# A change to a kernel

A Trainium2 kernel in raw Bass. Each change is traced through the code before it is run; then its result is given, and at the end why.

## The inputs

From the reference program:

~~~python
kernel_name = 'mk_flamingo_gated_d1_seqx_r8_f2f428'
~~~

The reference program's inputs, by name, type and shape:

~~~text
x: float32 [4, 256, 256]
itok_BxS_13_99985: int32 [4, 256]
ctx_2048: float32 [4, 256, 256]
g_xattn: float32 [1]
g_ffn: float32 [1]
L0_ffn_gamma: float32 [256]
L0_ffn_beta: float32 [256]
L0_ffn_mu: float32 [256, 16, 128]
L0_ffn_scale: float32 [1]
L0_ffn_W1: float32 [16, 256, 64]
L0_ffn_b1: float32 [16, 64]
L0_ffn_W2: float32 [16, 64, 256]
L0_ffn_b2: float32 [16, 256]
~~~

## The kernel

This version passes the check below. Parts that the changes do not touch are left out, as marked.

~~~python
from contextlib import ExitStack
import concourse.bass as bass
from concourse import mybir
F32 = mybir.dt.float32
F32R = mybir.dt.float32r
I32 = mybir.dt.int32
U8 = mybir.dt.uint8
BF16 = mybir.dt.bfloat16
ALU = mybir.AluOpType
ACT = mybir.ActivationFunctionType
AX = mybir.AxisListType
P = 128
VOCAB = 12500
LN_EPS = 1e-5
L2_EPS = 1e-12
def is_first(b):
    return isinstance(b, int) and b == 0
def nth(b, per_batch, j):
    return b * per_batch + (j + 1)
def flamingo_kernel(nc, x, ids, ctx, g_xattn, g_ffn, gamma, beta, mu, scale, W1, b1, W2, b2, out):
    B, N, D = x.shape
    E, F, _ = ctx.shape
    _, E2, S = mu.shape
    H = W1.shape[2]
    NT = N // P
    DK = D // P
    ES = E2 * S
    EH = E2 * H
    CW = 512
    NCH = ES // CW
    EPC = CW // S
    NG = E2 // 2
    PER_EXPERT = VOCAB // E
    assert (NT, DK, S, 2 * H, F, E, EPC) == (2, 2, P, P, D, 4, 4)
    es = ExitStack()
    with es:
        def sb(name, shape, dt=F32):
            return es.enter_context(nc.sbuf_tensor(name, shape, dt))
        def sem(name):
            return es.enter_context(nc.semaphore(name))
        x_all = sb("x_all", [P, B * NT, D])
        xc = sb("xc", [P, NT, D])
        hT_hi = sb("hT_hi", [P, DK * N], F32R)
        hT_lo = sb("hT_lo", [P, DK * N], F32R)
        ctxT_hi = sb("ctxT_hi", [P, DK, E * F], F32R)
        ctxT_lo = sb("ctxT_lo", [P, DK, E * F], F32R)
# ... lines 47 to 54 stand in the diff
        mu_lo = sb("mu_lo", [P, DK, ES], F32R)
        w1_hi = sb("w1_hi", [P, DK, EH], F32R)
        w1_lo = sb("w1_lo", [P, DK, EH], F32R)
        w2_hi = sb("w2_hi", [P, NG, D], F32R)
        w2_lo = sb("w2_lo", [P, NG, D], F32R)
        b1_bc = sb("b1_bc", [P, EH])
        b2_pad = sb("b2_pad", [P, D])
        gam = sb("gam", [P, D])
        bet = sb("bet", [P, D])
        ident = sb("ident", [P, P])
        G = sb("G", [P, NT, EH])
        lg = sb("lg", [P, NT, ES])
        dT = sb("dT", [P, 2, EPC, N])
        disp = sb("disp", [P, 2, NT, CW])
        cT_hi = sb("cT_hi", [P, 4, 2, N], F32R)
        cT_lo = sb("cT_lo", [P, 4, 2, N], F32R)
        hid = sb("hid", [P, 2, CW])
        h_hi = sb("h_hi", [P, NG, 4, H], F32R)
        h_lo = sb("h_lo", [P, NG, 4, H], F32R)
        qT_hi = sb("qT_hi", [P, 2, 2 * N], F32R)
        qT_lo = sb("qT_lo", [P, 2, 2 * N], F32R)
        esum = sb("esum", [P, (NT - 1) * E2 + P])
        esum_tiles = esum[:, 0:NT * E2].rearrange("p (t e) -> p t e", e=E2)
# ... lines 78 to 84 stand in the diff
            part = columns[:, taken[0]:taken[0] + n]
            taken[0] += n
            return part if len(shape) == 1 else part.rearrange("p (a b) -> p a b", b=shape[1])
        gates = cols(3)
# ... lines 89 to 94 stand in the diff
        mx, nmax_n = cols(NT, NCH), cols(NT)
        per_slot = cols(3, E2)
        nmax_s, Z_s, rZ_s = (per_slot[:, i, :] for i in range(3))
        Z_n = cols(3, NT)
        def as_f32(ap):
            return ap.bitcast(F32)
        ctx_raw = dT[:, :, :, :].rearrange("p a b c -> p (a b c)").rearrange("p (k d) -> p k d", d=D)
        w1_raw = G
        mu_sq = dT[:, :, :, :].rearrange("p a b c -> p (a b c)").rearrange("p (k c) -> p k c", k=DK)
        mu_raw = lg
# ... lines 105 to 126 stand in the diff
        (ac_warm, ac_w1, ac_w2, ac_ctx, ac_tg, ac_sq, ac_mu, ac_var1, ac_hT, ac_silu, ac_act, ac_var2, ac_ssq, ac_xT, ac_exp1,
         ac_disp, ac_G, ac_exp2, ac_gelu, ac_h, ac_cT, ac_Q, ac_sT) = map(
# ... lines 129 to 138 stand in the diff
        def token_tile(b, nt):
            return x_all[:, bass.ds(b * NT + nt, 1), :].rearrange("p a d -> p (a d)")
        def used(ring_bank, n=CW):
            return bank[ring_bank][:, 0:n]
        block = es.enter_context(nc.Block())
        @block.sync
        def _(sp):
            def load_x(b, done):
                sp.dma_start(x_all[:, b * NT:(b + 1) * NT, :],
                             x[b].rearrange("(t p) d -> p t d", p=P)).then_inc(done, 16)
# ... lines 149 to 159 stand in the diff
                sp.dma_start(w1_raw[:, k, :].rearrange("p (e h) -> p e h", h=H),
# ... lines 161 to 171 stand in the diff
                             x_all[:, bass.ds(b * NT, NT), :]).then_inc(stored, 16)
            sp.wait_ge(stored, 16 * B)
        @block.gpsimd
        def _(pool):
            pool.memset(ident[:, :], 0.0).then_inc(pl_zero, 1)
            pool.wait_ge(pl_zero, 1)
            pool.affine_select(out=ident[:, :], in_=ident[:, :], compare_op=ALU.not_equal, fill=1.0, base=0,
                               pattern=[[-1, P]], channel_multiplier=1).then_inc(pl_ident, 1)
            for tile, value in ((c_eps, LN_EPS), (c_1eps, 1.0 + LN_EPS), (c_eps2, LN_EPS * LN_EPS),
                                (c_mhalf, -0.5), (ones, 1.0), (esum[:, :], 0.0), (b2_pad[:, :], 0.0)):
                pool.memset(tile, value).then_inc(pl_const, 1)
            pool.wait_ge(pl_const, 7)
            def rstd1_step(a):
                pool.wait_ge(ac_var1, nth(a, NT, NT - 1))
# ... lines 186 to 197 stand in the diff
                pool.wait_ge(pl_rstd2, nth(a, 3, 0))
                pool.tensor_tensor(rstd2[:, 1, :], rstd2[:, 0, :], c_eps2[:, :], ALU.add).then_inc(pl_rstd2, 1)
                pool.wait_ge(pl_rstd2, nth(a, 3, 1))
                pool.tensor_tensor(rstd2[:, 2, :], rstd2[:, 1, :], c_mhalf[:, 0:NT], ALU.pow).then_inc(pl_rstd2, 1)
            def rnorm_step(a):
                pool.wait_ge(dv_ssg, a + 1)
                pool.tensor_tensor(rnorm[:, 0, :], ssg[:, :], c_mhalf[:, 0:NT], ALU.pow).then_inc(pl_rn, 1)
                pool.wait_ge(pl_rn, nth(a, 2, 0))
                if is_first(a):
                    pool.wait_ge(pl_scale, NT)
                pool.tensor_tensor(rnorm[:, 1, :], rnorm[:, 0, :], scale2[:, :], ALU.mult).then_inc(pl_rn, 1)
            def hidden_bias(b, q):
                pool.wait_ge(dv_hs, nth(b, 2, q))
                part = hid[:, q, :]
                pool.tensor_tensor(part, part, b1_bc[:, q * CW:(q + 1) * CW], ALU.add).then_inc(pl_hb, 1)
            def mu_r_step(c):
                part = slice(c * EPC, (c + 1) * EPC)
                pool.wait_ge(dv_mu_ss, c + 1)
                pool.tensor_tensor(mu_ss[:, 1, part], mu_ss[:, 0, part], c_mhalf[:, 0:EPC], ALU.pow).then_inc(pl_mu_r, 1)
                pool.wait_ge(pl_mu_r, c + 1)
                if c >= 2:
                    pool.wait_ge(pe_mu_bc, c - 1)
                pool.tensor_tensor(hid[:, c % 2, :].rearrange("p (j s) -> p j s", s=P),
                                   ident[:, :].unsqueeze(1).to_broadcast([P, EPC, P]),
                                   mu_ss[:, 1, part].unsqueeze(2).to_broadcast([P, EPC, P]), ALU.mult).then_inc(pl_diag, 1)
            def w1_lo_step(k):
                pool.wait_ge(ac_w1, k + 1)
                pool.tensor_tensor(w1_lo[:, k, :], w1_raw[:, k, :], as_f32(w1_hi[:, k, :]),
                                   ALU.subtract).then_inc(pl_w1, 1)
            def w2_lo_step(j):
                pool.wait_ge(ac_w2, j + 1)
                part = slice(j * NG // 2, (j + 1) * NG // 2)
                pool.tensor_tensor(w2_lo[:, part, :], w2_raw[:, part, :], as_f32(w2_hi[:, part, :]),
                                   ALU.subtract).then_inc(pl_w2, 1)
            rstd1_step(0)
# ... lines 233 to 240 stand in the diff
            mu_r_step(2)
            rnorm_step(0)
            mu_r_step(3)
            def iteration(b, a):
                if is_first(b):
                    for j in range(2):
                        w2_lo_step(j)
                if a is not None:
                    rstd1_step(a)
                if is_first(b):
                    for k in range(DK):
                        w1_lo_step(k)
                    for tile in (h_hi, h_lo):
# ... lines 254 to 266 stand in the diff
            with pool.Fori(1, B - 1) as b:
                iteration(b, b + 1)
            iteration(B - 1, None)
        @block.scalar
        def _(ac):
            def centred_square(a, var, xc_done, signal):
                for nt in range(NT):
# ... lines 274 to 276 left out
                    ac.activation(junk[:, :], xc[:, nt, :], ACT.Square, scale=float(D) ** -0.5,
                                  accum_out=var[:, nt:nt + 1]).then_inc(signal, 1)
            def hT_step(a):
                ac.wait_ge(pe_hT, a + 1)
                ac.wait_ge(pe_u, nth(a, E, -1))
                ac.activation(hT_hi[:, :], used(HT_BANK), ACT.Copy).then_inc(ac_hT, 1)
            def silu_step(a, e):
                ac.wait_ge(pe_u, nth(a, E, e))
                if e >= 2:
                    ac.wait_ge(dv_actlo, nth(a, E, e - 2))
                else:
                    ac.wait_ge(dv_actlo, nth(a, E, -1))
                ac.activation(act[:, e % 2, :], used(U_BANK[e]), ACT.Silu).then_inc(ac_silu, 1)
            def act_hi_step(a, e):
                ac.wait_ge(dv_act, nth(a, E, e))
# ... lines 292 to 301 stand in the diff
                for nt in range(NT):
                    ac.wait_ge(dv_xln, nth(a, NT, nt))
                    if nt:
                        ac.wait_ge(ac_ssq, nth(a, NT, nt - 1))
                    ac.activation(junk[:, :], xc[:, nt, :], ACT.Square,
                                  accum_out=ssq[:, nt:nt + 1]).then_inc(ac_ssq, 1)
            def xT_step(a):
                ac.wait_ge(pe_xT, a + 1)
                ac.activation(xT_hi[:, :], used(XT_BANK), ACT.Copy).then_inc(ac_xT, 1)
            def exp1(b, g):
                c = g // 2
                ac.wait_ge(dv_M1, nth(b, NG, g))
                ac.wait_ge(pe_T2, nth(b, 2 * NCH, 2 * (c - 2) + 1) if c >= 2 else nth(b, 2 * NCH, -1))
                for j in range(2):
                    s = 2 * g + j
                    last = ac.activation(dT[:, c % 2, s % EPC, :], bank[2 + g % 2][:, j * N:(j + 1) * N], ACT.Exp,
                                         bias=nmax_s[:, s:s + 1], accum_out=Z_s[:, s:s + 1])
                last.then_inc(ac_exp1, 1)
            def disp_step(b, c):
                ac.wait_ge(pe_T2, nth(b, 2 * NCH, 2 * c))
                ac.wait_ge(pe_h, nth(b, NCH, c - 2) if c >= 2 else nth(b, NCH, -1))
# ... lines 323 to 332 left out
            def exp2(b, c, nt):
                ac.wait_ge(dv_M2, b + 1)
                ac.wait_ge(pe_T1, nth(b, NG, 2 * c + 1))
                part = lg[:, nt, c * CW:(c + 1) * CW]
# ... lines 337 to 359 left out
            def sq_step(j):
                c, k = j // DK, j % DK
                ac.wait_ge(ld_mu[c], 16)
                if c >= 2:
                    ac.wait_ge(pe_mu_ss, c - 1)
                else:
                    ac.wait_ge(pe_ctxT, E)
                ac.activation(mu_sq[:, k, (c % 2) * CW:(c % 2 + 1) * CW], mu_raw[:, k, c * CW:(c + 1) * CW],
                              ACT.Square).then_inc(ac_sq, 1)
            def mu_hi_step(c, k):
                ac.wait_ge(dv_mun, DK * c + k + 1)
                part = slice(c * CW, (c + 1) * CW)
                ac.activation(mu_hi[:, k, part], mu_raw[:, k, part], ACT.Copy).then_inc(ac_mu, 1)
            def ctx_step(e):
                ac.wait_ge(pe_ctxT, e + 1)
                ac.activation(ctxT_hi[:, :, e * F:(e + 1) * F], used(2 + e % 2).rearrange("p (k f) -> p k f", k=DK),
# ... lines 376 to 379 left out
            def w2_hi_step(j):
                ac.wait_ge(ld_w2, 16)
                part = slice(j * NG // 2, (j + 1) * NG // 2)
                ac.activation(w2_hi[:, part, :], w2_raw[:, part, :], ACT.Copy).then_inc(ac_w2, 1)
            for column, gate in enumerate((g_xattn, g_ffn, scale)):
# ... lines 385 to 411 stand in the diff
            sq_step(6)
            sq_step(7)
            mu_hi_step(0, 0)
# ... lines 415 to 419 left out
            def iteration(b, a):
                if is_first(b):
# ... lines 422 to 427 left out
                if a is not None:
# ... lines 429 to 456 left out
                if a is not None:
                    silu_step(a, 0)
                    silu_step(a, 1)
                    act_hi_step(a, 0)
# ... lines 461 to 469 stand in the diff
                else:
                    gelu_step(b, 0)
                    h_hi_step(b, 0)
# ... lines 473 to 482 left out
                if a is not None:
# ... lines 484 to 494 left out
            with ac.Fori(1, B - 1) as b:
                iteration(b, b + 1)
            iteration(B - 1, None)
        @block.vector
        def _(dv):
            def split_lo(out_lo, whole, hi):
                return dv.tensor_tensor(out_lo, whole, as_f32(hi), ALU.subtract)
            def centre1(a):
                dv.wait_ge(pe_xT, nth(a, 1, -1))
                if is_first(a):
                    dv.wait_ge(ld_x0, 16)
                else:
                    dv.wait_ge(ld_x, 16 * (B - 1))
                for nt in range(NT):
                    dv.tensor_scalar(xc[:, nt, :], token_tile(a, nt), 1.0 / D, None, ALU.mult, ALU.add,
                                     accum_out=mean1[:, nt:nt + 1]).then_inc(dv_mean1, 1)
                for nt in range(NT):
# ... lines 512 to 523 stand in the diff
                for nt in range(NT):
                    dv.tensor_scalar(xc[:, nt, :], xc[:, nt, :], rstd1[:, 1, nt:nt + 1], None,
                                     ALU.mult).then_inc(dv_hn, 1)
            def hT_step(a):
# ... lines 528 to 546 stand in the diff
                    dv.tensor_scalar(xc[:, nt, :], token_tile(a, nt), sum2[:, 1, nt:nt + 1], None,
                                     ALU.add).then_inc(dv_xc2, 1)
            def x_ln_step(a):
                dv.wait_ge(ac_var2, nth(a, NT, NT - 1))
                dv.wait_ge(pl_rstd2, nth(a, 3, 2))
                for nt in range(NT):
                    dv.scalar_tensor_tensor(out=xc[:, nt, :], in0=xc[:, nt, :], scalar=rstd2[:, 2, nt:nt + 1],
                                            in1=gam[:, :], op0=ALU.mult, op1=ALU.mult).then_inc(dv_xg, 1)
                for nt in range(NT):
                    dv.wait_ge(dv_xg, nth(a, NT, nt))
                    dv.tensor_tensor(xc[:, nt, :], xc[:, nt, :], bet[:, :], ALU.add).then_inc(dv_xln, 1)
            def ssg_step(a):
                dv.wait_ge(ac_ssq, nth(a, NT, NT - 1))
                dv.wait_ge(pl_rn, nth(a, 2, -1))
                dv.tensor_scalar(ssg[:, :], ssq[:, :], L2_EPS * L2_EPS, None, ALU.max).then_inc(dv_ssg, 1)
            def xT_step(a):
                dv.wait_ge(ac_xT, a + 1)
                split_lo(xT_lo[:, :], used(XT_BANK), xT_hi[:, :]).then_inc(dv_xT, 1)
            def logits(b, j):
                c, nt = j // 2, j % 2
                dv.wait_ge(pl_rn, nth(b, 2, 1))
# ... lines 568 to 593 left out
            def hidden_scale(b, q):
                dv.wait_ge(dv_rZ, nth(b, 2, q))
                dv.wait_ge(dv_hlo, nth(b, 2, -1))
                dv.wait_ge(pe_h, nth(b, NCH, 2 * q + 1))
                dv.tensor_tensor(hid[:, q, :].rearrange("p (e h) -> p e h", h=H),
                                 used(6 + q).rearrange("p (e h) -> p e h", h=H),
                                 rZ_s[:, 8 * q:8 * q + 8].unsqueeze(2).to_broadcast([P, 8, H]),
                                 ALU.mult).then_inc(dv_hs, 1)
# ... lines 602 to 612 left out
            def Zn_step(b):
# ... lines 614 to 619 left out
                dv.tensor_scalar(Z_n[:, 2, :], Z_n[:, 1, :], tg[:, 1:2], None, ALU.mult).then_inc(dv_Zn, 1)
            def cT_step(b, g):
                dv.wait_ge(ac_cT, nth(b, NG, g))
                split_lo(cT_lo[:, g % 4, :, :].rearrange("p j n -> p (j n)"), used(T3_BANK[g % 4]),
                         cT_hi[:, g % 4, :, :].rearrange("p j n -> p (j n)")).then_inc(dv_cT, 1)
            def Q_step(b, c):
                dv.wait_ge(ac_Q, nth(b, NCH, c))
                split_lo(qT_lo[:, c % 2, :], used(c % 2), qT_hi[:, c % 2, :]).then_inc(dv_Q, 1)
            def final(b):
                dv.wait_ge(dv_Zn, nth(b, 3, 2))
                for nt in range(NT):
                    dv.wait_ge(pe_out, nth(b, NCH * NT, NT * (NCH - 1) + nt))
                    dv.scalar_tensor_tensor(out=token_tile(b, nt), in0=used(6 + nt, D), scalar=Z_n[:, 2, nt:nt + 1],
                                            in1=token_tile(b, nt), op0=ALU.mult, op1=ALU.add).then_inc(dv_fin, 1)
            def mu_lo_step(c, k):
                dv.wait_ge(ac_mu, DK * c + k + 1)
                part = slice(c * CW, (c + 1) * CW)
                split_lo(mu_lo[:, k, part], mu_raw[:, k, part], mu_hi[:, k, part]).then_inc(dv_mu, 1)
            def ctx_lo_step(e):
                dv.wait_ge(ac_ctx, e + 1)
# ... lines 640 to 653 stand in the diff
                part = mu_raw[:, k, c * CW:(c + 1) * CW]
                dv.tensor_tensor(part, used(MU_BC_BANK[c]), part, ALU.mult).then_inc(dv_mun, 1)
            def mu_ss_step(c):
                part = slice(c * EPC, (c + 1) * EPC)
                dv.wait_ge(pe_mu_ss, c + 1)
                dv.tensor_scalar(mu_ss[:, 0, part], bank[MU_SS_BANK][:, part], L2_EPS * L2_EPS, None,
                                 ALU.max).then_inc(dv_mu_ss, 1)
            centre1(0)
            norm1(0)
            ctx_lo_step(0)
# ... lines 664 to 688 stand in the diff
            mu_ss_step(2)
            dv.wait_ge(ld_rows, 32)
            x_ln_step(0)
            mu_ss_step(3)
            mu_lo_step(0, 0)
            mu_lo_step(0, 1)
            xT_step(0)
            ssg_step(0)
            mun_step(1, 0)
            mun_step(1, 1)
            mu_lo_step(1, 0)
            mu_lo_step(1, 1)
            def iteration(b, a):
# ... lines 702 to 726 stand in the diff
                max_s(b, 3)
                disp_step(b, 0)
                if a is not None:
# ... lines 730 to 739 left out
                disp_step(b, 2)
                esum_step(b, 0)
                hidden_scale(b, 0)
# ... lines 743 to 773 stand in the diff
                cT_step(b, 5)
                Q_step(b, 1)
                cT_step(b, 6)
                cT_step(b, 7)
                if a is None:
                    esum_step(b, 3)
                if a is not None:
                    x_ln_step(a)
                Q_step(b, 2)
                if a is not None:
# ... lines 784 to 786 left out
                if a is not None:
# ... lines 788 to 794 left out
        def _(pe):
            def mm(out_ap, lhsT, rhs, start, stop):
                return pe.matmul(out_ap, lhsT, rhs, start=start, stop=stop, skip_group_check=True)
            def mm_split(out_ap, lhs, rhs, start, stop):
                mm(out_ap, lhs[0], rhs[0], start, False)
                mm(out_ap, lhs[0], rhs[1], False, False)
                return mm(out_ap, lhs[1], rhs[0], False, stop)
            def hT_transposes(a):
                pe.wait_ge(pl_ident, 1)
                for nt in range(NT):
                    pe.wait_ge(dv_hn, nth(a, NT, nt))
                    for k in range(DK):
                        last = pe.transpose(bank[HT_BANK][:, k * N + nt * P:k * N + (nt + 1) * P],
                                            xc[:, nt, k * P:(k + 1) * P], ident[:, :])
                last.then_inc(pe_hT, 1)
            def u_step(a, e):
                if e == 0:
                    pe.wait_ge(ac_hT, a + 1)
                    pe.wait_ge(dv_hT, a + 1)
                for f in range(2):
                    for k in range(DK):
                        cols = slice(e * F + f * P, e * F + (f + 1) * P)
                        rows = slice(k * N, (k + 1) * N)
                        last = mm_split(bank[U_BANK[e]][:, f * N:(f + 1) * N],
                                        (ctxT_hi[:, k, cols], ctxT_lo[:, k, cols]),
                                        (hT_hi[:, rows], hT_lo[:, rows]), k == 0, k == DK - 1)
                last.then_inc(pe_u, 1)
# ... lines 822 to 834 stand in the diff
                    pe.wait_ge(dv_xln, nth(a, NT, nt))
                    for k in range(DK):
                        last = pe.transpose(bank[XT_BANK][:, k * N + nt * P:k * N + (nt + 1) * P],
                                            xc[:, nt, k * P:(k + 1) * P], ident[:, :])
                last.then_inc(pe_xT, 1)
            def x_rows(k, nt):
                rows = slice(k * N + nt * P, k * N + (nt + 1) * P)
                return xT_hi[:, rows], xT_lo[:, rows]
            def L_step(b, j):
                c, nt = j // 2, j % 2
                cols = slice(c * CW, (c + 1) * CW)
                if is_first(b):
                    pe.wait_ge(ac_mu, DK * (c + 1))
                    pe.wait_ge(dv_mu, DK * (c + 1))
                if j < 2:
                    pe.wait_ge(ac_xT, b + 1)
                    pe.wait_ge(dv_xT, b + 1)
                    pe.wait_ge(dv_Q, nth(b, NCH, -1))
                else:
                    pe.wait_ge(dv_L, nth(b, 2 * NCH, j - 2))
                for k in range(DK):
                    last = mm_split(used(j % 2), x_rows(k, nt), (mu_hi[:, k, cols], mu_lo[:, k, cols]),
                                    k == 0, k == DK - 1)
                last.then_inc(pe_L, 1)
            def G_step(b, i):
                ch, nt = i // 2, i % 2
                cols = slice(ch * CW, (ch + 1) * CW)
                if i < 2:
                    pe.wait_ge(dv_L, nth(b, 2 * NCH, 6 + i))
                else:
                    pe.wait_ge(ac_G, nth(b, 4, i - 2))
                for k in range(DK):
                    last = mm_split(used(i % 2), x_rows(k, nt), (w1_hi[:, k, cols], w1_lo[:, k, cols]),
                                    k == 0, k == DK - 1)
                last.then_inc(pe_G, 1)
            def T1_step(b, g):
                c = g // 2
                pe.wait_ge(dv_L, nth(b, 2 * NCH, 2 * c + 1))
                if g >= 2:
                    pe.wait_ge(ac_exp1, nth(b, NG, g - 2))
# ... lines 875 to 882 stand in the diff
                        last = pe.transpose(bank[2 + g % 2][:, j * N + nt * P:j * N + (nt + 1) * P],
                                            lg[:, nt, s:s + S], ident[:, :])
                last.then_inc(pe_T1, 1)
            def T2_step(b, c):
                pe.wait_ge(ac_exp1, nth(b, NG, 2 * c + 1))
                for nt in range(NT):
                    if c == 0:
                        pe.wait_ge(dv_cT, nth(b, NG, -1))
                    else:
                        pe.wait_ge((ac_disp, dv_disp)[nt], nth(b, NCH, c - 1))
                    for j in range(EPC):
                        last = pe.transpose(bank[4 + nt][:, j * S:(j + 1) * S],
                                            dT[:, c % 2, j, nt * P:(nt + 1) * P], ident[:, :])
                    last.then_inc(pe_T2, 1)
            def h_step(b, c):
                pe.wait_ge(ac_disp, nth(b, NCH, c))
                pe.wait_ge(dv_disp, nth(b, NCH, c))
                pe.wait_ge(ac_G, nth(b, 4, 2 * (c // 2) + 1))
                pe.wait_ge(dv_fin, nth(b, NT, -1))
                for j in range(EPC):
                    e = c * EPC + j
                    for nt in range(NT):
                        last = mm(bank[6 + c // 2][:, (e % 8) * H:(e % 8 + 1) * H],
# ... lines 906 to 908 left out
            def T3_step(b, a, g):
# ... lines 910 to 918 left out
                for j in range(2):
                    for nt in range(NT):
                        s = (2 * g + j) * S
                        last = pe.transpose(bank[T3_BANK[g % 4]][:, j * N + nt * P:j * N + (nt + 1) * P],
                                            lg[:, nt, s:s + S], ident[:, :])
                last.then_inc(pe_T3, 1)
            def Q_step(b, c):
# ... lines 926 to 930 left out
                for i in range(2):
                    p = 2 * c + i
                    for t in range(2):
                        lhs = [w[:, p, 2 * t:2 * t + 2, :].rearrange("p a h -> p (a h)") for w in (h_hi, h_lo)]
                        last = mm_split(bank[c % 2][:, i * N:(i + 1) * N], lhs,
                                        (cT_hi[:, p % 4, t, :], cT_lo[:, p % 4, t, :]), t == 0, t == 1)
                last.then_inc(pe_Q, 1)
            def sT_transposes(b):
                pe.wait_ge(dv_es, nth(b, NCH, NCH - 1))
                pe.wait_ge(dv_cT, nth(b, NG, 4))
                for nt in range(NT):
                    last = pe.transpose(bank[ST_BANK][:, nt * P:(nt + 1) * P], esum[:, nt * E2:nt * E2 + P], ident[:, :])
                last.then_inc(pe_sT, 1)
            def out_step(b, c):
# ... lines 945 to 948 left out
                for nt in range(NT):
                    if c == NCH - 1:
                        mm(used(6 + nt, D), esumT[:, nt * P:(nt + 1) * P], b2_pad[:, :], False, False)
                    for i in range(2):
                        p = 2 * c + i
                        rows = slice(i * N + nt * P, i * N + (nt + 1) * P)
                        last = mm_split(used(6 + nt, D), (qT_hi[:, c % 2, rows], qT_lo[:, c % 2, rows]),
                                        (w2_hi[:, p, :], w2_lo[:, p, :]), p == 0, p == NG - 1)
                    last.then_inc(pe_out, 1)
            def ctx_transposes(e):
                pe.wait_ge(pl_ident, 1)
                pe.wait_ge(ld_ctx[e], 16)
                if e >= 2:
                    pe.wait_ge(dv_ctx, e - 1)
                for f in range(2):
                    for k in range(DK):
                        last = pe.transpose(bank[2 + e % 2][:, k * F + f * P:k * F + (f + 1) * P],
                                            ctx_raw[:, e * 2 + f, k * P:(k + 1) * P], ident[:, :])
                last.then_inc(pe_ctxT, 1)
            def mu_squares(c):
                pe.wait_ge(pl_const, 7)
                pe.wait_ge(ac_sq, DK * (c + 1))
                if c == 0:
                    pe.wait_ge(dv_ctx, E)
                else:
                    pe.wait_ge(dv_mu_ss, c)
                for j in range(EPC):
                    s = c * EPC + j
                    for k in range(DK):
                        last = mm(bank[MU_SS_BANK][:, s:s + 1],
                                  mu_sq[:, k, (c % 2) * CW + j * P:(c % 2) * CW + (j + 1) * P], ones[:, 0:1],
                                  k == 0, k == DK - 1)
                last.then_inc(pe_mu_ss, 1)
            def mu_spread(c):
                pe.wait_ge(pl_diag, c + 1)
# ... lines 984 to 990 stand in the diff
                pe.wait_ge(dv_ctx, e + 1)
            ctx_transposes(0)
            ctx_transposes(1)
# ... lines 994 to 1010 left out
            mu_spread(0)
            mu_squares(2)
            mu_squares(3)
            pe.wait_ge(dv_mu_ss, NCH)
# ... lines 1015 to 1025 stand in the diff
                T1_step(b, 0)
                T1_step(b, 1)
                L_step(b, 4)
# ... lines 1029 to 1032 left out
                if a is not None:
# ... lines 1034 to 1039 left out
                if is_first(b):
                    pe.wait_ge(ac_w1, DK)
                    pe.wait_ge(pl_w1, DK)
# ... lines 1043 to 1060 left out
                pe.wait_ge(dv_disp, nth(b, NCH, NCH - 1))
# ... lines 1062 to 1067 left out
                if a is not None:
# ... lines 1069 to 1072 left out
                if a is not None:
# ... lines 1074 to 1076 left out
                T3_step(b, a, 5)
                Q_step(b, 0)
                Q_step(b, 1)
# ... lines 1080 to 1086 stand in the diff
                    pe.wait_ge(ld_late, 32)
                out_step(b, 0)
                Q_step(b, 2)
# ... lines 1090 to 1093 left out
                if a is not None:
# ... lines 1095 to 1098 left out
            with pe.Fori(1, B - 1) as b:
                iteration(b, b + 1)
            iteration(B - 1, None)
_INS = ["x", "itok_BxS_13_99985", "ctx_2048", "g_xattn", "g_ffn", "L0_ffn_gamma", "L0_ffn_beta", "L0_ffn_mu",
        "L0_ffn_scale", "L0_ffn_W1", "L0_ffn_b1", "L0_ffn_W2", "L0_ffn_b2"]
def kernel(**inputs):
    import numpy as np
    import concourse.bacc as bacc
    from concourse.bass_utils import run_bass_kernel_spmd
    nc = bacc.Bacc("TRN2", target_bir_lowering=False, num_devices=1)
    arrays, args = {}, []
    for name in _INS:
        a = np.ascontiguousarray(inputs[name])
        arrays[f"in_{name}"] = a
        args.append(nc.dram_tensor(f"in_{name}", a.shape, mybir.dt.from_np(a.dtype), kind="ExternalInput").ap())
    out = nc.dram_tensor("out_x", inputs["x"].shape, F32, kind="ExternalOutput").ap()
    flamingo_kernel(nc, *args, out)
    r = run_bass_kernel_spmd(nc, [arrays], core_ids=[0])
    return r.results[0]["out_x"]
~~~

## The check

Each version is built for the chip and then run in the instruction-level simulator with its race detector on. The run must end, and the outputs must be finite and agree with the reference within bounds. A version can fail by a data race, a semaphore race, a deadlock, NaN or inf, wrong values, a read of memory that it has not written, or a refusal by the build. The simulator fills memory that was never written with NaN and refuses most reads of bytes that still belong to an earlier tile. The race detector takes semaphore waits and drains, with what follows from them, as order. Queue order serves between TensorE's matmuls and transposes, except in the row-tile case below; on another engine it does not order a compute instruction's write after an earlier compute instruction's read, whatever the distance. It also counts as data races, when nothing orders them, two engines on one PSUM bank and 32-partition quadrant, reads included; two matmuls from different row tiles of one tiling mode into one bank and quadrant; and two Pool instructions in which different Q7 cores both read or both write the same 16 partitions, the cores being counted from each operand's start partition. A wait on an engine's compute instruction covers its earlier compute instructions. Most reads of SBUF or PSUM bytes last written under another tensor's name are refused, padding included.

## Change 1, to the kernel above

~~~diff
--- before.py
+++ after.py
@@ -47,8 +47,6 @@
         act = sb("act", [P, 2, 2 * N])
         act_hi = sb("act_hi", [P, 2, 2 * N], F32R)
         act_lo = sb("act_lo", [P, 2, 2 * N], F32R)
-        cls = sb("cls", [P, B * N], U8)
-        mask = sb("mask", [P, E, N], BF16)
         xT_hi = sb("xT_hi", [P, DK * N], F32R)
         xT_lo = sb("xT_lo", [P, DK * N], F32R)
         mu_hi = sb("mu_hi", [P, DK, ES], F32R)
@@ -78,7 +76,7 @@
         esumT = sb("esumT", [P, N])
         ones = esumT[:, 0:P]
         junk = sb("junk", [P, D], U8)
-        columns = sb("columns", [P, 124])
+        columns = sb("columns", [P, 180])
         taken = [0]
         def cols(*shape):
             n = shape[0] * (shape[1] if len(shape) > 1 else 1)
@@ -89,6 +87,8 @@
         tg = cols(2)
         scale2 = cols(NT)
         c_eps, c_1eps, c_eps2, c_mhalf = cols(NT), cols(NT), cols(NT), cols(E2)
+        ids_raw, ids_f, cls = cols(B * NT), cols(B * NT), cols(B * NT)
+        pick = cols(E, NT)
         mean1, var1, rstd1 = cols(NT), cols(NT), cols(2, NT)
         sum2, var2, rstd2 = cols(2, NT), cols(NT), cols(3, NT)
         ssq, ssg, rnorm = cols(NT), cols(NT), cols(2, NT)
@@ -105,22 +105,21 @@
         mu_ss = per_slot
         disp_flat = disp[:, :, :, :].rearrange("p a b c -> p (a b c)")
         w2_raw = disp_flat.rearrange("p (k d) -> p k d", d=D)
-        ids_raw = disp_flat[:, 0:B * N].bitcast(I32)
-        ids_f = disp_flat[:, B * N:2 * B * N]
         bank = [es.enter_context(nc.psum_tensor(f"bank{i}", [P, CW], F32)) for i in range(8)]
         U_BANK = (0, 1, 4, 5)
+        Y_BANK = (6, 7, 6, 7)
         T3_BANK = (2, 3, 4, 5)
         HT_BANK, XT_BANK, ST_BANK = 6, 3, 2
-        MU_BC_BANK = (2, 4, 5, 2)
+        MU_BC_BANK = (2, 4, 5, 7)
         MU_SS_BANK = 3
         ld_x0, ld_x, ld_ids, ld_w1, ld_w2, ld_gates, ld_rows, ld_late = map(
             sem, ("ld_x0", "ld_x", "ld_ids", "ld_w1", "ld_w2", "ld_gates", "ld_rows", "ld_late"))
         ld_mu = [sem(f"ld_mu{c}") for c in range(NCH)]
         ld_ctx = [sem(f"ld_ctx{e}") for e in range(E)]
         stored = sem("stored")
-        (pl_zero, pl_ident, pl_const, pl_scale, pl_w1, pl_w2, pl_mu_r, pl_diag, pl_rstd1, pl_mask, pl_hb, pl_hzero, pl_rstd2,
+        (pl_zero, pl_ident, pl_const, pl_scale, pl_w1, pl_w2, pl_mu_r, pl_diag, pl_rstd1, pl_hb, pl_hzero, pl_rstd2,
          pl_rn) = map(sem, ("pl_zero", "pl_ident", "pl_const", "pl_scale", "pl_w1", "pl_w2", "pl_mu_r", "pl_diag", "pl_rstd1",
-                            "pl_mask", "pl_hb", "pl_hzero", "pl_rstd2", "pl_rn"))
+                            "pl_hb", "pl_hzero", "pl_rstd2", "pl_rn"))
         (pe_ctxT, pe_mu_ss, pe_mu_bc, pe_hT, pe_u, pe_y, pe_xT, pe_L, pe_T1, pe_T2, pe_G, pe_h, pe_T3, pe_Q, pe_sT,
          pe_out) = map(sem, ("pe_ctxT", "pe_mu_ss", "pe_mu_bc", "pe_hT", "pe_u", "pe_y", "pe_xT", "pe_L", "pe_T1",
                              "pe_T2", "pe_G", "pe_h", "pe_T3", "pe_Q", "pe_sT", "pe_out"))
@@ -129,10 +128,10 @@
             sem, ("ac_warm", "ac_w1", "ac_w2", "ac_ctx", "ac_tg", "ac_sq", "ac_mu", "ac_var1", "ac_hT", "ac_silu", "ac_act", "ac_var2",
                   "ac_ssq", "ac_xT", "ac_exp1", "ac_disp", "ac_G", "ac_exp2", "ac_gelu", "ac_h", "ac_cT", "ac_Q",
                   "ac_sT"))
-        (dv_ids, dv_cls, dv_mask, dv_ctx, dv_mu_ss, dv_mun, dv_mu, dv_mean1, dv_xc1, dv_hn, dv_hT, dv_act, dv_actlo, dv_x1,
+        (dv_ids, dv_cls, dv_pick, dv_ctx, dv_mu_ss, dv_mun, dv_mu, dv_mean1, dv_xc1, dv_hn, dv_hT, dv_act, dv_actlo, dv_x1,
          dv_nm2, dv_xc2, dv_xg, dv_xln, dv_ssg, dv_xT, dv_L, dv_M1, dv_M2, dv_disp, dv_rZ, dv_hs, dv_es, dv_Zn,
          dv_hlo, dv_cT, dv_Q, dv_fin) = map(
-            sem, ("dv_ids", "dv_cls", "dv_mask", "dv_ctx", "dv_mu_ss", "dv_mun", "dv_mu", "dv_mean1", "dv_xc1", "dv_hn",
+            sem, ("dv_ids", "dv_cls", "dv_pick", "dv_ctx", "dv_mu_ss", "dv_mun", "dv_mu", "dv_mean1", "dv_xc1", "dv_hn",
                   "dv_hT", "dv_act", "dv_actlo", "dv_x1", "dv_nm2", "dv_xc2", "dv_xg", "dv_xln", "dv_ssg", "dv_xT",
                   "dv_L", "dv_M1", "dv_M2", "dv_disp", "dv_rZ", "dv_hs", "dv_es", "dv_Zn", "dv_hlo", "dv_cT", "dv_Q",
                   "dv_fin"))
@@ -149,11 +148,11 @@
             load_x(0, ld_x0)
             for e in range(E):
                 sp.dma_start(ctx_raw[:, 2 * e:2 * e + 2, :], ctx[e].rearrange("(f p) d -> p f d", p=P)).then_inc(ld_ctx[e], 16)
-                if e == 1:
-                    sp.dma_start(ids_raw, ids.rearrange("b n -> (b n)").partition_broadcast(P)).then_inc(ld_ids, 16)
             for c in range(NCH):
                 sp.dma_start(mu_raw[:, :, c * CW:(c + 1) * CW],
                              mu[:, c * EPC:(c + 1) * EPC].rearrange("(k p) e s -> p k (e s)", p=P)).then_inc(ld_mu[c], 16)
+                if c == 0:
+                    sp.dma_start(ids_raw.bitcast(I32), ids.rearrange("b (t p) -> p (b t)", p=P)).then_inc(ld_ids, 16)
             sp.dma_start(gam[:, :], gamma.partition_broadcast(P)).then_inc(ld_rows, 16)
             sp.dma_start(bet[:, :], beta.partition_broadcast(P)).then_inc(ld_rows, 16)
             for k in range(DK):
@@ -161,11 +160,10 @@
                              W1[:, k * P:(k + 1) * P, :].rearrange("e p h -> p e h")).then_inc(ld_w1, 16)
             for b in range(1, B):
                 load_x(b, ld_x)
+            sp.dma_start(w2_raw, W2.rearrange("(j two) h d -> (two h) j d", two=2)).then_inc(ld_w2, 16)
             sp.dma_start(b1_bc[:, :], b1.rearrange("e h -> (e h)").partition_broadcast(P)).then_inc(ld_late, 16)
             sp.wait_ge(pl_const, 7)
             sp.dma_start(b2_pad[0:E2, :], b2).then_inc(ld_late, 16)
-            sp.wait_ge(dv_cls, 2 * (E - 1))
-            sp.dma_start(w2_raw, W2.rearrange("(j two) h d -> (two h) j d", two=2)).then_inc(ld_w2, 16)
             with sp.Fori(0, B) as b:
                 sp.wait_ge(dv_fin, nth(b, NT, NT - 1))
                 sp.dma_start(out[bass.ds(b, 1)].rearrange("a (t p) d -> p (a t) d", p=P),
@@ -186,12 +184,6 @@
                 pool.tensor_tensor(rstd1[:, 0, :], var1[:, :], c_eps[:, :], ALU.add).then_inc(pl_rstd1, 1)
                 pool.wait_ge(pl_rstd1, nth(a, 2, 0))
                 pool.tensor_tensor(rstd1[:, 1, :], rstd1[:, 0, :], c_mhalf[:, 0:NT], ALU.pow).then_inc(pl_rstd1, 1)
-            def mask_step(a, e):
-                pool.wait_ge(ac_silu, nth(a, E, e))
-                pool.wait_ge(dv_mask, nth(a, E, e))
-                part = act[:, e % 2, :].rearrange("p (f n) -> p f n", f=2)
-                pool.tensor_tensor(part, part, mask[:, e, :].unsqueeze(1).to_broadcast([P, 2, N]),
-                                   ALU.mult).then_inc(pl_mask, 1)
             def rstd2_step(a):
                 pool.wait_ge(ac_var2, nth(a, NT, NT - 1))
                 pool.tensor_tensor(rstd2[:, 0, :], var2[:, :], c_1eps[:, :], ALU.mult).then_inc(pl_rstd2, 1)
@@ -233,8 +225,6 @@
             pool.wait_ge(ld_gates, 48)
             for nt in range(NT):
                 pool.tensor_copy(scale2[:, nt:nt + 1], gates[:, 2:3]).then_inc(pl_scale, 1)
-            for e in range(E):
-                mask_step(0, e)
             mu_r_step(0)
             rstd2_step(0)
             mu_r_step(1)
@@ -254,13 +244,8 @@
                         pool.memset(as_f32(tile[:, :, :, :]), 0.0).then_inc(pl_hzero, 1)
                     pool.wait_ge(ld_late, 32)
                 hidden_bias(b, 0)
-                if a is not None:
-                    mask_step(a, 0)
-                    mask_step(a, 1)
                 hidden_bias(b, 1)
                 if a is not None:
-                    mask_step(a, 2)
-                    mask_step(a, 3)
                     rstd2_step(a)
                     rnorm_step(a)
             iteration(0, 1)
@@ -292,10 +277,15 @@
                 ac.wait_ge(pe_y, nth(a, E, e - 2) if e >= 2 else nth(a, E, -1))
                 ac.activation(act_hi[:, e % 2, :], act[:, e % 2, :], ACT.Copy).then_inc(ac_act, 1)
             def var1_step(a):
-                ac.wait_ge(ac_ssq, nth(a, NT, -1))
+                if is_first(a):
+                    ac.wait_ge(ac_warm, 1)
+                else:
+                    ac.wait_ge(ac_ssq, nth(a, NT, -1))
                 centred_square(a, var1, dv_xc1, ac_var1)
             def var2_step(a):
                 ac.wait_ge(ac_var1, nth(a, NT, NT - 1))
+                if is_first(a):
+                    ac.wait_ge(ac_warm, 2)
                 centred_square(a, var2, dv_xc2, ac_var2)
             def ssq_step(a):
                 ac.wait_ge(ac_var2, nth(a, NT, NT - 1))
@@ -385,27 +375,27 @@
                 ac.dma_start(gates[:, column:column + 1], gate.partition_broadcast(P)).then_inc(ld_gates, 16)
             ac.wait_ge(pl_const, 7)
             ac.activation(junk[:, 0:NT], c_eps[:, :], ACT.Square).then_inc(ac_warm, 1)
-            ac.wait_ge(ac_warm, 1)
             var1_step(0)
             ctx_step(0)
             ctx_step(1)
+            ac.wait_ge(ld_gates, 48)
+            ac.activation(tg[:, :], gates[:, 0:2], ACT.Tanh).then_inc(ac_tg, 1)
+            ac.activation(junk[:, 0:NT], c_eps[:, :], ACT.Silu).then_inc(ac_warm, 1)
             hT_step(0)
             ctx_step(2)
             ctx_step(3)
-            ac.wait_ge(ld_gates, 48)
-            ac.activation(tg[:, :], gates[:, 0:2], ACT.Tanh).then_inc(ac_tg, 1)
             silu_step(0, 0)
             sq_step(0)
             silu_step(0, 1)
-            sq_step(1)
             act_hi_step(0, 0)
             act_hi_step(0, 1)
             silu_step(0, 2)
-            sq_step(2)
             silu_step(0, 3)
             act_hi_step(0, 2)
+            act_hi_step(0, 3)
+            sq_step(1)
+            sq_step(2)
             sq_step(3)
-            act_hi_step(0, 3)
             sq_step(4)
             sq_step(5)
             var2_step(0)
@@ -461,9 +451,9 @@
                     act_hi_step(a, 1)
                     silu_step(a, 2)
                     silu_step(a, 3)
+                    act_hi_step(a, 2)
                     cT_step(b, 0)
                     cT_step(b, 1)
-                    act_hi_step(a, 2)
                     act_hi_step(a, 3)
                     gelu_step(b, 0)
                     h_hi_step(b, 0)
@@ -512,12 +502,15 @@
                     dv.wait_ge(dv_mean1, nth(a, NT, nt))
                     dv.tensor_scalar(xc[:, nt, :], token_tile(a, nt), mean1[:, nt:nt + 1], None,
                                      ALU.subtract).then_inc(dv_xc1, 1)
-            def mask_step(a):
-                dv.wait_ge(pl_mask, nth(a, E, -1))
-                dv.wait_ge(dv_cls, E - 1 if is_first(a) else 2 * (E - 1))
+            def pick_step(a):
+                dv.wait_ge(dv_x1, nth(a, E * NT, -1))
+                dv.wait_ge(dv_cls, E - 1)
                 for e in range(E):
-                    dv.tensor_scalar(mask[:, e, :], cls[:, bass.ds(a * N, N)], e, None,
-                                     ALU.is_equal).then_inc(dv_mask, 1)
+                    dv.tensor_scalar(pick[:, e, :], cls[:, bass.ds(a * NT, NT)], e, None,
+                                     ALU.is_equal).then_inc(dv_pick, 1)
+                dv.wait_ge(ac_tg, 1)
+                dv.wait_ge(dv_pick, nth(a, E + 1, E - 1))
+                dv.tensor_scalar(pick[:, :, :], pick[:, :, :], tg[:, 0:1], None, ALU.mult).then_inc(dv_pick, 1)
             def norm1(a):
                 dv.wait_ge(ac_var1, nth(a, NT, NT - 1))
                 dv.wait_ge(pl_rstd1, nth(a, 2, 1))
@@ -528,19 +521,24 @@
                 dv.wait_ge(ac_hT, a + 1)
                 split_lo(hT_lo[:, :], used(HT_BANK), hT_hi[:, :]).then_inc(dv_hT, 1)
             def act_step(a, e):
-                dv.wait_ge(pl_mask, nth(a, E, e))
+                dv.wait_ge(ac_silu, nth(a, E, e))
                 dv.tensor_tensor(act[:, e % 2, :], used(U_BANK[e]), act[:, e % 2, :], ALU.mult).then_inc(dv_act, 1)
             def act_lo_step(a, e):
                 dv.wait_ge(ac_act, nth(a, E, e))
                 split_lo(act_lo[:, e % 2, :], act[:, e % 2, :], act_hi[:, e % 2, :]).then_inc(dv_actlo, 1)
-            def x1_step(a):
-                dv.wait_ge(ac_tg, 1)
-                dv.wait_ge(pe_y, nth(a, E, E - 1))
-                for nt in range(NT):
-                    dv.scalar_tensor_tensor(out=token_tile(a, nt), in0=used(6 + nt, D), scalar=tg[:, 0:1],
-                                            in1=token_tile(a, nt), op0=ALU.mult, op1=ALU.add,
-                                            accum_out=sum2[:, 0, nt:nt + 1]).then_inc(dv_x1, 1)
-                dv.wait_ge(dv_x1, nth(a, NT, NT - 1))
+            def add_y(a, e):
+                dv.wait_ge(dv_pick, nth(a, E + 1, E))
+                dv.wait_ge(pe_y, nth(a, E, e))
+                for nt in range(NT):
+                    if e:
+                        dv.wait_ge(dv_x1, nth(a, E * NT, (e - 1) * NT + nt))
+                    dv.scalar_tensor_tensor(out=token_tile(a, nt), in0=bank[Y_BANK[e]][:, nt * D:(nt + 1) * D],
+                                            scalar=pick[:, e, nt:nt + 1], in1=token_tile(a, nt),
+                                            op0=ALU.mult, op1=ALU.add,
+                                            **(dict(accum_out=sum2[:, 0, nt:nt + 1]) if e == E - 1 else {})
+                                            ).then_inc(dv_x1, 1)
+            def centre2(a):
+                dv.wait_ge(dv_x1, nth(a, E * NT, E * NT - 1))
                 dv.tensor_scalar(sum2[:, 1, :], sum2[:, 0, :], -1.0 / D, None, ALU.mult).then_inc(dv_nm2, 1)
                 dv.wait_ge(dv_nm2, a + 1)
                 for nt in range(NT):
@@ -640,14 +638,14 @@
                 part = slice(e * F, (e + 1) * F)
                 split_lo(ctxT_lo[:, :, part], used(2 + e % 2).rearrange("p (k f) -> p k f", k=DK),
                          ctxT_hi[:, :, part]).then_inc(dv_ctx, 1)
-            def class_step(e, first):
-                part = slice(0, N) if first else slice(N, B * N)
+            def class_step(e):
                 if e == 1:
-                    dv.tensor_scalar(cls[:, part], ids_f[:, part], PER_EXPERT, None, ALU.is_ge).then_inc(dv_cls, 1)
+                    dv.wait_ge(dv_ids, 1)
+                    dv.tensor_scalar(cls[:, :], ids_f[:, :], PER_EXPERT, None, ALU.is_ge).then_inc(dv_cls, 1)
                 else:
-                    dv.wait_ge(dv_cls, e - 1 if first else E - 1 + e - 1)
-                    dv.scalar_tensor_tensor(out=cls[:, part], in0=ids_f[:, part], scalar=e * PER_EXPERT,
-                                            in1=cls[:, part], op0=ALU.is_ge, op1=ALU.add).then_inc(dv_cls, 1)
+                    dv.wait_ge(dv_cls, e - 1)
+                    dv.scalar_tensor_tensor(out=cls[:, :], in0=ids_f[:, :], scalar=e * PER_EXPERT,
+                                            in1=cls[:, :], op0=ALU.is_ge, op1=ALU.add).then_inc(dv_cls, 1)
             def mun_step(c, k):
                 dv.wait_ge(ac_sq, DK * c + k + 1)
                 dv.wait_ge(pe_mu_bc, c + 1)
@@ -664,25 +662,26 @@
             ctx_lo_step(1)
             hT_step(0)
             ctx_lo_step(2)
+            ctx_lo_step(3)
             dv.wait_ge(ld_ids, 16)
-            dv.tensor_copy(ids_f, ids_raw).then_inc(dv_ids, 1)
-            ctx_lo_step(3)
-            dv.wait_ge(dv_ids, 1)
+            dv.tensor_copy(ids_f, ids_raw.bitcast(I32)).then_inc(dv_ids, 1)
             for e in range(1, E):
-                class_step(e, True)
-            mask_step(0)
+                class_step(e)
+            pick_step(0)
             act_step(0, 0)
             act_step(0, 1)
             act_lo_step(0, 0)
             act_lo_step(0, 1)
             act_step(0, 2)
+            act_step(0, 3)
             act_lo_step(0, 2)
-            act_step(0, 3)
             act_lo_step(0, 3)
+            add_y(0, 0)
+            add_y(0, 1)
             mu_ss_step(0)
-            for e in range(1, E):
-                class_step(e, False)
-            x1_step(0)
+            add_y(0, 2)
+            add_y(0, 3)
+            centre2(0)
             mu_ss_step(1)
             mun_step(0, 0)
             mun_step(0, 1)
@@ -702,25 +701,24 @@
                 logits(b, 0)
                 logits(b, 1)
                 if is_first(b):
-                    mun_step(2, 0)
-                    mun_step(2, 1)
-                if a is not None:
+                    for k in range(DK):
+                        mun_step(2, k)
+                    for k in range(DK):
+                        mu_lo_step(2, k)
+                elif a is not None:
                     centre1(a)
-                if is_first(b):
-                    mu_lo_step(2, 0)
-                    mu_lo_step(2, 1)
                 logits(b, 2)
                 logits(b, 3)
-                if is_first(b):
-                    mun_step(3, 0)
-                    mun_step(3, 1)
                 max_s(b, 0)
                 max_s(b, 1)
+                if is_first(b):
+                    centre1(a)
+                    for k in range(DK):
+                        mun_step(3, k)
+                    for k in range(DK):
+                        mu_lo_step(3, k)
                 if a is not None:
                     norm1(a)
-                if is_first(b):
-                    mu_lo_step(3, 0)
-                    mu_lo_step(3, 1)
                 logits(b, 4)
                 logits(b, 5)
                 max_s(b, 2)
@@ -743,31 +741,35 @@
                 rZ_step(b, 1)
                 esum_step(b, 1)
                 if a is not None:
-                    mask_step(a)
+                    pick_step(a)
                 disp_step(b, 3)
                 esum_step(b, 2)
                 if a is not None:
                     act_step(a, 0)
                     act_step(a, 1)
-                hidden_scale(b, 1)
-                if a is not None:
                     act_lo_step(a, 0)
                     act_lo_step(a, 1)
+                hidden_scale(b, 1)
+                if a is not None:
                     esum_step(b, 3)
                     act_step(a, 2)
                     act_step(a, 3)
+                    act_lo_step(a, 2)
                 else:
                     hidden_lo(b, 0)
                 cT_step(b, 0)
                 cT_step(b, 1)
                 if a is not None:
-                    act_lo_step(a, 2)
                     act_lo_step(a, 3)
+                    add_y(a, 0)
+                    add_y(a, 1)
                     hidden_lo(b, 0)
                 cT_step(b, 2)
                 cT_step(b, 3)
                 if a is not None:
-                    x1_step(a)
+                    add_y(a, 2)
+                    add_y(a, 3)
+                    centre2(a)
                 hidden_lo(b, 1)
                 cT_step(b, 4)
                 Q_step(b, 0)
@@ -822,13 +824,15 @@
             def y_step(a, e):
                 pe.wait_ge(ac_act, nth(a, E, e))
                 pe.wait_ge(dv_actlo, nth(a, E, e))
+                if e >= 2:
+                    pe.wait_ge(dv_x1, nth(a, E * NT, (e - 2) * NT + NT - 1))
                 for nt in range(NT):
                     for f in range(2):
                         tok = slice(f * N + nt * P, f * N + (nt + 1) * P)
                         cols = slice(e * F, (e + 1) * F)
-                        last = mm_split(used(6 + nt, D), (act_hi[:, e % 2, tok], act_lo[:, e % 2, tok]),
-                                        (ctxT_hi[:, f, cols], ctxT_lo[:, f, cols]),
-                                        e == 0 and f == 0, e == E - 1 and f == 1)
+                        last = mm_split(bank[Y_BANK[e]][:, nt * D:(nt + 1) * D],
+                                        (act_hi[:, e % 2, tok], act_lo[:, e % 2, tok]),
+                                        (ctxT_hi[:, f, cols], ctxT_lo[:, f, cols]), f == 0, f == 1)
                 last.then_inc(pe_y, 1)
             def xT_transposes(a):
                 for nt in range(NT):
@@ -875,8 +879,6 @@
                 else:
                     pe.wait_ge(ac_sT, nth(b, 1, -1))
                     pe.wait_ge(dv_xT, b + 1)
-                    if is_first(b):
-                        pe.wait_ge(dv_mun, DK * NCH)
                 for j in range(2):
                     for nt in range(NT):
                         s = (2 * g + j) * S
@@ -984,7 +986,7 @@
                 if c in (1, 2):
                     pe.wait_ge(dv_act, c + 2)
                 if c == 3:
-                    pe.wait_ge(dv_mun, DK)
+                    pe.wait_ge(dv_x1, E * NT)
                 mm(used(MU_BC_BANK[c]), ones[:, :], hid[:, c % 2, :], True, True).then_inc(pe_mu_bc, 1)
             def ctx_ready(e):
                 pe.wait_ge(ac_ctx, e + 1)
@@ -1015,11 +1017,10 @@
             xT_transposes(0)
             mu_spread(1)
             def iteration(b, a):
-                if is_first(b):
-                    mu_spread(2)
                 L_step(b, 0)
                 L_step(b, 1)
                 if is_first(b):
+                    mu_spread(2)
                     mu_spread(3)
                 L_step(b, 2)
                 L_step(b, 3)
@@ -1080,7 +1081,7 @@
                 T3_step(b, a, 6)
                 T3_step(b, a, 7)
                 if a is not None:
-                    pe.wait_ge(dv_x1, nth(a, NT, NT - 1))
+                    pe.wait_ge(dv_x1, nth(a, E * NT, E * NT - 1))
                 if is_first(b):
                     pe.wait_ge(ac_w2, 2)
                     pe.wait_ge(pl_w2, 2)
~~~

### Trace

1. Hunks in order.
- `cls` U8 and `mask` BF16 tensors go; `columns` grows from 124 to 180.
- New `ids_raw, ids_f, cls` and `pick` come out of `columns`.
- `ids_raw`/`ids_f` leave `disp`; `Y_BANK = (6, 7, 6, 7)`; `MU_BC_BANK[3]` goes from 2 to 7.
- `pl_mask` goes; `dv_mask` becomes `dv_pick`.
- The ids DMA moves after mu chunk 0, with a strided source; the W2 load moves up and loses its `dv_cls` wait.
- Pool `mask_step` and its calls go.
- ACT: `var1_step`/`var2_step` get first-trip `ac_warm` waits; Tanh moves up; a second warm-up (Silu) writes `junk`; silu, sq, act_hi and cT calls are reordered.
- DVE: `pick_step`, `add_y` and `centre2` replace `mask_step` and `x1_step`; `class_step` is unified; the first and steady orders change, with `act_lo_step(a, 0/1)` now before `hidden_scale(b, 1)`.
- PE: `y_step` writes one bank per expert; the T3 wait on `dv_mun` goes; `mu_spread(3)` waits on `dv_x1`; the `dv_x1` count becomes 8 per batch.

2. Does `columns` hold everything? NG*D must fill `w2_raw` (2*2*512 = 2048 with D = 256), so NG = 8 and E2 = 16. The old sum is 3+2+2+(2+2+2+16)+8+12+8+8+2+48+6 = 121. The new part is 6B + 8. The old id views took 2*B*256 of 2048 columns, so B is at most 4, giving at most 153 of 180. SBUF shrinks.

3. Is the class data right? The source `"b (t p) -> p (b t)"` puts token t*128+p of batch b in partition p, column b*2+t. `token_tile` uses the same layout, and `cls[:, bass.ds(a * NT, NT)]` picks the two columns. The last dim steps 128 elements, which the Trainium skill describes as one descriptor per element: slow, but 128*8 descriptors are far below the limit. The copy waits `ld_ids` 16. `class_step(1)` waits `dv_ids` 1, steps 2 and 3 wait `dv_cls` 1 and 2, and `pick_step` waits 3. These reads close.

4. `pick` counts: five increments per batch. The in-place multiply waits 5a+4 and `add_y` waits 5a+5. For a = 0 these are 4 and 5; for a = 2, 14 and 15. Overwriting `pick` waits `dv_x1` at 8a, which covers the reads of batch a-1. `tg` is covered by `ac_tg`.

5. Arithmetic of the gate: the mask used to multiply the activation before the product with ctx. It is now a per-token factor on each expert's y, times tanh. Since y is linear in the activation, the sum over experts is equal. Only e = 3 takes `accum_out`, on the finished row, so `sum2[:, 0]` is the full sum, and `centre2` waits for 8a+8.

6. Two groups in one y bank: nt = 0 starts and finishes in columns 0 to 255, then nt = 1 starts at 256. The second start clears bits of a finished group, not its data. Expert 2 reuses bank 6 after `dv_x1` 8a+2, and expert 3 reuses bank 7 after 8a+4. Those are the right `add_y` reads.

7. mu broadcasts: c = 3 goes to bank 7 after `dv_x1` 8, the last batch 0 y read. c = 2 in bank 5 waits `dv_act` 4. PE issues both before `L_step(b, 2)`, and `mu_r_step(3)` needs only `pe_mu_bc` 2, reached by `mu_spread(1)`, so no cycle appears here. DVE reads bank 7 in `mun_step(3, k)` before `disp_step(b, 0)`, and `h_step` into bank 7 waits on later `dv_disp`. The removed T3 wait concerned bank 2, whose late broadcast is gone.

8. W2 load: it writes `disp`, which no longer holds ids. The first DVE and ACT writes of `disp` come in iteration 0. The W2 readers' ordering against them is partly in left-out lines, but the diff does not weaken it.

9. What orders the new Silu write of `junk[:, 0:NT]`? ACT issues Square (warm 1), `var1_step(0)`, `ctx_step(0)`, `ctx_step(1)`, `ac.wait_ge(ld_gates, 48)`, Tanh, then Silu into `junk`. The two Squares of `var1_step(0)` write `junk[:, :]` and signal `ac_var1` 1 and 2. The waits before the Silu are `pe_ctxT` 1 and 2 and `ld_gates` 48. `ctx_transposes(0)` and `(1)` depend on `pl_ident` and `ld_ctx` only, and the gate DMAs were issued before the Squares. Nothing there follows from `ac_var1` 2. The nt = 1 Square and the Silu therefore write the same bytes of `junk` with only ACT queue order between them. Between compute instructions the check accepts queue order for TensorE alone, the row-tile case apart. The other `junk` writers all wait for the previous one (`ac_ssq` nt-1, `ac_var1`, `ac_var2`, `ac_warm`), although nothing reads `junk`. The later wait `ac_warm` 2 orders Silu before var2, but not var1 before Silu.

10. Steady bank 7: who keeps `y_step(a, 1)` off it while DVE reads the hidden sums? `hidden_scale(b, 1)` reads `used(6 + q)`, that is bank 7. The old order put `act_lo_step(a, 0)` after it, so `dv_actlo` covered that read. Now `act_lo_step(a, 0)` and `(a, 1)` come before it. For b = 0, a = 1: `y_step(1, 1)` waits `ac_act` 6 and `dv_actlo` 6, both reachable with `hidden_scale(0, 1)` still pending. Its `e >= 2` wait does not apply. Unless another wait holds it, it then starts a group in bank 7 under the DVE read. Bank 6 is safe, since `hidden_scale(b, 0)` precedes. The PE call lines around the y steps are left out and could hold another wait; none is printed.

11. Other reordered calls: `act_step(a, 2)` reuses slot 0 of `act`. `silu_step(a, 2)` waits `dv_actlo` for e = 0, and `act_hi_step(a, 2)` waits `pe_y` for e = 0, with the new `act_hi` still ahead of cT on ACT. The DVE `act_lo_step(a, 2)` before `cT_step(b, 0)` goes with that ACT order, which the diff supplies. No cycle shows in the printed lines.

12. Weighing: step 9 rests on printed lines and occurs in the preamble on every schedule, so it is met first. Step 10 is a second unordered pair, on PSUM, unless an unseen wait covers it. Remaining doubt is whether the detector counts two same-queue ACT writes several instructions apart. The forecast is a data race, first on `junk`, then on bank 7.

Verdict before the run: it fails with a data race (chance of passing: 21 in 100).

### Result

The version was refused by the build.

~~~text
ValueError: Your last dimension for in_itok_BxS_13_99985 ap.ap=[[1, 128], [128, 8]] isn't contiguous! This results in O(n) DMAs for 1 element each. Fix or silence with `dma_start(..., allow_slow_non_contiguous=True)` or `with nc.allow_non_contiguous_dma(reason=...)`, which add [1, 1] padding
  line 1116, in kernel: flamingo_kernel(nc, *args, out)
  line 143, in flamingo_kernel: @block.sync
  line 155, in _: sp.dma_start(ids_raw.bitcast(I32), ids.rearrange("b (t p) -> p (b t)", p=P)).then_inc(ld_ids, 16)
~~~

## Trying a fix

The build refuses the ids load. Its `ap.ap=[[1, 128], [128, 8]]` is the source side: `"b (t p) -> p (b t)"` gives 128 partitions one element apart, then 8 columns 128 elements apart, so every run is one element. The changed ids line set this off. Step 3 saw the stride of 128 but held it to be only slow. The repair has to supply a contiguous last dimension and still put each class beside its token. No printed step depends on token order; the sums over tokens are order-free. Partition p can therefore hold tokens 2p and 2p+1: ids then read pairs at step 1. The x load and the out store must take the same order, so all three lines change. The option that silences the message is not used.

~~~diff
--- before.py
+++ after.py
@@ -145,5 +145,5 @@
             def load_x(b, done):
                 sp.dma_start(x_all[:, b * NT:(b + 1) * NT, :],
-                             x[b].rearrange("(t p) d -> p t d", p=P)).then_inc(done, 16)
+                             x[b].rearrange("(p t) d -> p t d", p=P)).then_inc(done, 16)
             load_x(0, ld_x0)
             for e in range(E):
@@ -153,5 +153,6 @@
                              mu[:, c * EPC:(c + 1) * EPC].rearrange("(k p) e s -> p k (e s)", p=P)).then_inc(ld_mu[c], 16)
                 if c == 0:
-                    sp.dma_start(ids_raw.bitcast(I32), ids.rearrange("b (t p) -> p (b t)", p=P)).then_inc(ld_ids, 16)
+                    sp.dma_start(ids_raw.bitcast(I32).rearrange("p (b t) -> p b t", t=NT),
+                                 ids.rearrange("b (p t) -> p b t", p=P)).then_inc(ld_ids, 16)
             sp.dma_start(gam[:, :], gamma.partition_broadcast(P)).then_inc(ld_rows, 16)
             sp.dma_start(bet[:, :], beta.partition_broadcast(P)).then_inc(ld_rows, 16)
@@ -167,5 +168,5 @@
             with sp.Fori(0, B) as b:
                 sp.wait_ge(dv_fin, nth(b, NT, NT - 1))
-                sp.dma_start(out[bass.ds(b, 1)].rearrange("a (t p) d -> p (a t) d", p=P),
+                sp.dma_start(out[bass.ds(b, 1)].rearrange("a (p t) d -> (a p) t d", p=P),
                              x_all[:, bass.ds(b * NT, NT), :]).then_inc(stored, 16)
             sp.wait_ge(stored, 16 * B)
~~~

The ids source becomes 128 partitions by 4 batches by 2 adjacent elements, so the refusal should go. Load, class columns and store agree on token 2p+t, and no tile size or semaphore count changes. The risk is what the refusal hid: the Silu warm-up writes `junk` with no wait on `ac_var1`, and bank 7 may be written under `hidden_scale(b, 1)`. Both remain, so a data race is more likely than a pass. Chance of passing: 20 in 100.

The patched version failed with a data race.

~~~text
RaceCondition: Single-core race (core 0)
WRITE(junk) without proper synchronization with prior op WRITE(junk) which is Activation instruction #6, but this WRITE is only synchronized with Activation instructions through #5.
Prior Instruction I-240 : ACT Activation wait:S[ac_var1]>=1 out=[dt.uint8@junk_set:[[256, 128], [1, 256]], dt.float32@columns_set+64:[[180, 128], [1, 1]]] in=[dt.float32@xc_set+256:[[512, 128], [1, 256]], 0, 0.0625, 0] func=ActivationFunctionType.Square  update:S[ac_var1]++1
Current Instruction I-247 : ACT Activation out=[dt.uint8@junk_set:[[256, 128], [1, 2]]] in=[dt.float32@columns_set+7:[[180, 128], [1, 2]], 0, 1, 0] func=ActivationFunctionType.Silu  update:S[ac_warm]++1
~~~

### A second try, on top of the first

The contiguous load cured the refusal: the version now builds and runs. A fault that the refusal hid now shows, the one that step 9 found. The prior write I-240 is the nt = 1 Square of `var1_step(0)`, Activation instruction #6; it raises `ac_var1` to 2. The current write I-247 is the Silu warm-up into the first two columns of `junk`, synchronised only through #5. The change added it without a wait. Waiting for `ac_var1` at NT before it covers both Squares, which ACT issued earlier. Step 10 names the same slip in bank 7: `y_step(a, 1)` no longer follows the read of `hidden_scale(b, 1)` in any printed line. That read raises `dv_hs` to 2(b+1) = 2a, so expert 1 waits for that count; the new DVE order stays.

~~~diff
--- before.py
+++ after.py
@@ -382,4 +382,5 @@
             ac.wait_ge(ld_gates, 48)
             ac.activation(tg[:, :], gates[:, 0:2], ACT.Tanh).then_inc(ac_tg, 1)
+            ac.wait_ge(ac_var1, NT)
             ac.activation(junk[:, 0:NT], c_eps[:, :], ACT.Silu).then_inc(ac_warm, 1)
             hT_step(0)
@@ -828,4 +829,6 @@
                 if e >= 2:
                     pe.wait_ge(dv_x1, nth(a, E * NT, (e - 2) * NT + NT - 1))
+                elif e == 1:
+                    pe.wait_ge(dv_hs, nth(a, 2, -1))
                 for nt in range(NT):
                     for f in range(2):
~~~

The `junk` writes become a waited chain. For a = 0 the `dv_hs` wait asks for 0; later it asks for an increment whose DVE step follows `act_lo_step(a, 1)` directly. It needs `pe_h`, and those matmuls likely precede the y steps on PE, since the earlier order already required that. No deadlock is then expected. Left-out lines may hide another race among the reordered steps, but the printed ones close, so a pass is somewhat more likely than not. Chance of passing: 66 in 100.

The patched version passed the check.

The pass confirms that the contiguous pairs and the waits satisfy the check; the patched version was not run on a chip. It cures the refusal and the `junk` race. The `dv_hs` wait was not tested alone and may add order that left-out PE lines already supply. That the `pe_h` matmuls stand ahead of the y steps on PE was inferred, since the y step calls are in left-out lines. Tokens 2p and 2p+1 now share a partition. Moving `hidden_scale(b, 1)` back before `act_lo_step(a, 0)` would restore the old bank 7 order.

## Why change 1 failed

The deciding rule comes from the first message: in raw Bass the builder raises ValueError on a DMA's non-contiguous last dimension unless the call or a surrounding context allows it. The original load, `ids.rearrange("b n -> (b n)").partition_broadcast(P)`, kept its last dim contiguous.

The second fault has its rule in the check and in the race message: on ACT, queue order alone does not order two writes of the same bytes, even where nothing reads them. Before the change the only warm-up wrote `junk` ahead of the Squares, and `ac.wait_ge(ac_warm, 1)` ordered it.

On a chip. The build refuses this version, so no program exists and nothing reaches a chip.

The trace in hindsight. Step 3 met the first fault and closed it wrongly. It noted that "the last dim steps 128 elements", cited one descriptor per element, and tested that only against the descriptor limit. It assumed that a legal but slow pattern would build. The mapping and the descriptor count in that step were right for the layout of that version.

Step 12 ranked `junk` first, yet a refusal while building precedes any race. Step 9 was right about its pair: once the load built, the first race reported was that one, between the nt = 1 Square and the Silu. The doubt in step 12 about two ACT writes several instructions apart is settled too: the detector counts them.

Steps 1 and 7 misname the removed `dv_mun` wait. The hunk at line 875 lies in `T1_step`, not in `T3_step`. `T1_step(b, 0)` writes bank 2, so the reason that step 7 gives for the removal, that the late broadcast has left bank 2, still holds.

Step 10 stays open. The patched version adds a wait for that bank 7 pair together with the `junk` wait. The passing run does not show whether a left-out line already ordered the pair.

To carry over. When a change rearranges the DRAM side of a DMA, write out the [step, count] pairs of the source. In raw Bass, a last dim that isn't contiguous, as here with a step of 128, is refused by this builder unless the call or its context allows it, however few the descriptors. A refusal can hide a race, so carry the trace through the rest: outside TensorE, a new write to a scratch tile must be ordered after the previous write by a wait, a drain or what follows from them, even if nothing reads the tile and both writes are on one engine.
